# Causal masking of the intra-chunk decay matrix moved from the exponent to the score matrix, with small reordering of the block schedule

A Trainium2 kernel in raw Bass, reviewed for correctness before it was run.

## The reference

~~~python
import numpy as np
import jax
import jax.numpy as jnp
def _softmax(x, axis=-1):
    return jax.nn.softmax(x, axis=axis)
def _gelu(x):
    return jax.nn.gelu(x, approximate=True)
def _silu(x):
    return jax.nn.silu(x)
def _sigmoid(x):
    return jax.nn.sigmoid(x)
def _layernorm(x, axis=-1, eps=1e-05):
    m = jnp.mean(x, axis=axis, keepdims=True)
    v = jnp.var(x, axis=axis, keepdims=True)
    return (x - m) / jnp.sqrt(v + eps)
def _scatter_add(tgt, idx, src, axis=0):
    return tgt.at[idx].add(src)
def _segment_sum(src, seg, n):
    return jax.ops.segment_sum(src, seg, n)
kernel_name = 'mk_prb_d1_jaxref_r4_b65854'
def setup_inputs(seed: int=0):
    np.random.seed(seed)
    _w = jnp.asarray
    def _L0_attn_setup():
        import math
        import jax, jax.numpy as jnp
        import numpy as np
        D_MODEL = 512
        EXPAND = 2
        D_INNER = EXPAND * D_MODEL
        HEADDIM = 64
        NHEADS = D_INNER // HEADDIM
        D_STATE = 128
        CHUNK = 64
        D_CONV = 4
        NGROUPS = 1
        X_PROJ_DIM = D_INNER + NHEADS + 2 * NGROUPS * D_STATE
        BATCH, SEQLEN = (2, 1024)
        def segsum(x):
            T = x.shape[-1]
            cs = jnp.cumsum(x, axis=-1)
            ss = cs[..., :, None] - cs[..., None, :]
            mask = jnp.tril(jnp.ones((T, T), dtype=bool))
            return jnp.where(mask, ss, -jnp.inf)
        def ssd(X, A, B, C, block_len):
            b, l = (X.shape[0], X.shape[1])
            g = B.shape[2]
            h = X.shape[2] // g
            c = l // block_len
            X = X.astype(jnp.float32).reshape(b, c, block_len, g, h, HEADDIM)
            B = B.astype(jnp.float32).reshape(b, c, block_len, g, D_STATE)
            C = C.astype(jnp.float32).reshape(b, c, block_len, g, D_STATE)
            A = A.astype(jnp.float32).reshape(b, c, block_len, g, h)
            A = jnp.transpose(A, (0, 3, 4, 1, 2))
            A_cumsum = jnp.cumsum(A, axis=-1)
            L = jnp.exp(segsum(A))
            Y_diag = jnp.einsum('bclgn,bcsgn,bghcls,bcsghp->bclghp', C, B, L, X)
            decay_states = jnp.exp(A_cumsum[..., -1:] - A_cumsum)
            states = jnp.einsum('bclgn,bghcl,bclghp->bcghpn', B, decay_states, X)
            init = jnp.zeros_like(states[:, :1])
            states = jnp.concatenate([init, states], axis=1)
            chunk_A = jnp.pad(A_cumsum[..., -1], ((0, 0), (0, 0), (0, 0), (1, 0)))
            decay_chunk = jnp.exp(segsum(chunk_A))
            new_states = jnp.einsum('bghzc,bcghpn->bzghpn', decay_chunk, states)
            states, final_state = (new_states[:, :-1], new_states[:, -1])
            state_decay_out = jnp.exp(A_cumsum)
            Y_off = jnp.einsum('bclgn,bcghpn,bghcl->bclghp', C, states, state_decay_out)
            Y = (Y_diag + Y_off).reshape(b, l, g * h, HEADDIM)
            final_state = final_state.reshape(b, g * h, HEADDIM, D_STATE)
            return (Y, final_state)
        key = jax.random.key(seed)
        ks = jax.random.split(key, 8)
        s = 0.02
        u = jax.random.uniform(ks[6], (NHEADS,))
        dt0 = jnp.exp(u * (math.log(0.1) - math.log(0.001)) + math.log(0.001))
        inv_dt = dt0 + jnp.log(-jnp.expm1(-dt0))
        dt_std = NHEADS ** (-0.5)
        return {'x': jax.random.normal(ks[0], (BATCH, SEQLEN, D_MODEL), jnp.float32), 'in_proj_w': jax.random.normal(ks[1], (2 * D_INNER, D_MODEL), jnp.float32) * s, 'conv_w': jax.random.normal(ks[2], (D_INNER, D_CONV), jnp.float32) * s, 'conv_b': jnp.zeros((D_INNER,), jnp.float32), 'x_proj_w': jax.random.normal(ks[3], (X_PROJ_DIM, D_INNER), jnp.float32) * s, 'dt_proj_w': jax.random.uniform(ks[4], (NHEADS, NHEADS), jnp.float32, -dt_std, dt_std), 'dt_proj_b': inv_dt, 'A_log': jnp.log(jnp.arange(1, NHEADS + 1, dtype=jnp.float32)), 'D': jnp.ones((NHEADS,), jnp.float32), 'out_proj_w': jax.random.normal(ks[5], (D_MODEL, D_INNER), jnp.float32) * s}
    _L0_attn_in = _L0_attn_setup()
    def _L0_ffn_setup():
        import jax, jax.numpy as jnp
        import numpy as np
        EPS = 1e-08
        def _quantize(w):
            gamma = jnp.mean(jnp.abs(w))
            return jnp.clip(jnp.round(w / (gamma + EPS)), -1.0, 1.0)
        def _bitlinear(x, w):
            return jnp.matmul(x, _quantize(w).T)
        key = jax.random.key(seed)
        k1, k2, k3, k4 = jax.random.split(key, 4)
        d, h = (512, 1408)
        x = jax.random.normal(k1, (4, 512, d), dtype=jnp.float32)
        w1 = jax.random.normal(k2, (h, d), dtype=jnp.float32)
        w2 = jax.random.normal(k3, (h, d), dtype=jnp.float32)
        w3 = jax.random.normal(k4, (d, h), dtype=jnp.float32)
        return {'x': x, 'w1': w1, 'w2': w2, 'w3': w3}
    _L0_ffn_in = _L0_ffn_setup()
    _d = {'L0_attn_x': _L0_attn_in['x'], 'L0_attn_in_proj_w': _L0_attn_in['in_proj_w'], 'L0_attn_conv_w': _L0_attn_in['conv_w'], 'L0_attn_conv_b': _L0_attn_in['conv_b'], 'L0_attn_x_proj_w': _L0_attn_in['x_proj_w'], 'L0_attn_dt_proj_w': _L0_attn_in['dt_proj_w'], 'L0_attn_dt_proj_b': _L0_attn_in['dt_proj_b'], 'L0_attn_A_log': _L0_attn_in['A_log'], 'L0_attn_D': _L0_attn_in['D'], 'L0_attn_out_proj_w': _L0_attn_in['out_proj_w'], 'L0_ffn_w1': _L0_ffn_in['w1'], 'L0_ffn_w2': _L0_ffn_in['w2'], 'L0_ffn_w3': _L0_ffn_in['w3']}
    _x0 = _d['L0_attn_x']
    _d['L0_attn_x'] = jax.random.normal(jax.random.fold_in(jax.random.key(seed), 1), (2, 2048, 512), dtype=_x0.dtype)
    del _x0
    return _d
def reference(L0_attn_x, L0_attn_in_proj_w, L0_attn_conv_w, L0_attn_conv_b, L0_attn_x_proj_w, L0_attn_dt_proj_w, L0_attn_dt_proj_b, L0_attn_A_log, L0_attn_D, L0_attn_out_proj_w, L0_ffn_w1, L0_ffn_w2, L0_ffn_w3):
    def _L0_attn_ref(x, in_proj_w, conv_w, conv_b, x_proj_w, dt_proj_w, dt_proj_b, A_log, D, out_proj_w):
        import math
        import jax, jax.numpy as jnp
        import numpy as np
        D_MODEL = 512
        EXPAND = 2
        D_INNER = EXPAND * D_MODEL
        HEADDIM = 64
        NHEADS = D_INNER // HEADDIM
        D_STATE = 128
        CHUNK = 64
        D_CONV = 4
        NGROUPS = 1
        X_PROJ_DIM = D_INNER + NHEADS + 2 * NGROUPS * D_STATE
        BATCH, SEQLEN = (2, 1024)
        def segsum(x):
            T = x.shape[-1]
            cs = jnp.cumsum(x, axis=-1)
            ss = cs[..., :, None] - cs[..., None, :]
            mask = jnp.tril(jnp.ones((T, T), dtype=bool))
            return jnp.where(mask, ss, -jnp.inf)
        def ssd(X, A, B, C, block_len):
            b, l = (X.shape[0], X.shape[1])
            g = B.shape[2]
            h = X.shape[2] // g
            c = l // block_len
            X = X.astype(jnp.float32).reshape(b, c, block_len, g, h, HEADDIM)
            B = B.astype(jnp.float32).reshape(b, c, block_len, g, D_STATE)
            C = C.astype(jnp.float32).reshape(b, c, block_len, g, D_STATE)
            A = A.astype(jnp.float32).reshape(b, c, block_len, g, h)
            A = jnp.transpose(A, (0, 3, 4, 1, 2))
            A_cumsum = jnp.cumsum(A, axis=-1)
            L = jnp.exp(segsum(A))
            Y_diag = jnp.einsum('bclgn,bcsgn,bghcls,bcsghp->bclghp', C, B, L, X)
            decay_states = jnp.exp(A_cumsum[..., -1:] - A_cumsum)
            states = jnp.einsum('bclgn,bghcl,bclghp->bcghpn', B, decay_states, X)
            init = jnp.zeros_like(states[:, :1])
            states = jnp.concatenate([init, states], axis=1)
            chunk_A = jnp.pad(A_cumsum[..., -1], ((0, 0), (0, 0), (0, 0), (1, 0)))
            decay_chunk = jnp.exp(segsum(chunk_A))
            new_states = jnp.einsum('bghzc,bcghpn->bzghpn', decay_chunk, states)
            states, final_state = (new_states[:, :-1], new_states[:, -1])
            state_decay_out = jnp.exp(A_cumsum)
            Y_off = jnp.einsum('bclgn,bcghpn,bghcl->bclghp', C, states, state_decay_out)
            Y = (Y_diag + Y_off).reshape(b, l, g * h, HEADDIM)
            final_state = final_state.reshape(b, g * h, HEADDIM, D_STATE)
            return (Y, final_state)
        b, l, _ = x.shape
        xz = x @ in_proj_w.T
        x_branch, z_branch = jnp.split(xz, 2, axis=-1)
        xt = jnp.transpose(x_branch, (0, 2, 1))
        kern = conv_w[:, None, :]
        y = jax.lax.conv_general_dilated(xt, kern, window_strides=(1,), padding=[(D_CONV - 1, 0)], dimension_numbers=('NCH', 'OIH', 'NCH'), feature_group_count=D_INNER)
        x_branch = jnp.transpose(y + conv_b[None, :, None], (0, 2, 1))
        x_branch = jax.nn.silu(x_branch)
        proj = x_branch @ x_proj_w.T
        X = proj[..., :D_INNER].reshape(b, l, NHEADS, HEADDIM)
        dt = proj[..., D_INNER:D_INNER + NHEADS]
        Bm = proj[..., D_INNER + NHEADS:D_INNER + NHEADS + NGROUPS * D_STATE].reshape(b, l, NGROUPS, D_STATE)
        Cm = proj[..., D_INNER + NHEADS + NGROUPS * D_STATE:].reshape(b, l, NGROUPS, D_STATE)
        dt = jax.nn.softplus(dt @ dt_proj_w.T + dt_proj_b)
        A = -jnp.exp(A_log)
        X_scaled = X * dt[..., None]
        A_scaled = A[None, None, :] * dt
        Y, _ = ssd(X_scaled, A_scaled, Bm, Cm, CHUNK)
        Y = Y.astype(x.dtype)
        Y = Y + X * D[None, None, :, None]
        Y = Y.reshape(b, l, D_INNER)
        Y = Y * jax.nn.silu(z_branch)
        return Y @ out_proj_w.T
    def _L0_ffn_ref(x, w1, w2, w3):
        import jax, jax.numpy as jnp
        import numpy as np
        EPS = 1e-08
        def _quantize(w):
            gamma = jnp.mean(jnp.abs(w))
            return jnp.clip(jnp.round(w / (gamma + EPS)), -1.0, 1.0)
        def _bitlinear(x, w):
            return jnp.matmul(x, _quantize(w).T)
        x1 = _bitlinear(x, w1)
        x2 = _bitlinear(x, w2)
        hidden = jax.nn.sigmoid(x1) * x2
        return _bitlinear(hidden, w3)
    x = L0_attn_x
    xn = _layernorm(x, axis=-1)
    x = x + _L0_attn_ref(xn, L0_attn_in_proj_w, L0_attn_conv_w, L0_attn_conv_b, L0_attn_x_proj_w, L0_attn_dt_proj_w, L0_attn_dt_proj_b, L0_attn_A_log, L0_attn_D, L0_attn_out_proj_w) + _L0_ffn_ref(xn, L0_ffn_w1, L0_ffn_w2, L0_ffn_w3)
    return x
_drawn_inputs = setup_inputs
def setup_inputs(seed=0):
    import zlib
    import numpy as np
    out = dict(_drawn_inputs(seed))
    spreads = {'L0_attn_conv_b': (0.0, 0.1), 'L0_attn_D': (1.0, 0.2)}
    factors = {}
    for name, (base, spread) in spreads.items():
        noise = np.random.default_rng([zlib.crc32(name.encode()), seed]).standard_normal(out[name].shape)
        drawn = base * np.exp(spread * noise) if base else spread * noise
        out[name] = jnp.asarray(drawn.astype(out[name].dtype))
    for name, factor in factors.items():
        out[name] = (out[name] * factor).astype(out[name].dtype)
    return out
~~~

## The kernel before

This version passed the check below.

Parts that the change does not touch are left out, as marked.

~~~python
from contextlib import ExitStack
import numpy as np
import concourse.bass as bass
from concourse import mybir
ACT = mybir.ActivationFunctionType
ALU = mybir.AluOpType
F32 = mybir.dt.float32
F16 = mybir.dt.float16
BF16 = mybir.dt.bfloat16
FP8 = mybir.dt.float8e4
P = 128
DMA = 16
XN_SCALE = 2.0 ** 5
W_SCALE = 2.0 ** 8
CONV_SCALE = 2.0 ** 7
S_SCALE = 2.0 * CONV_SCALE
Y_SCALE = 2.0 ** 10
XDT_SCALE = 2.0 ** 10
M_SCALE = 2.0 ** 6
HID_SCALE = 2.0 * XN_SCALE
class Token:
    def __init__(self, stream, section, count):
        self.stream, self.section, self.count = stream, section, count
class Stream:
    def __init__(self, name, setup_sem, block_sem, step=1):
        self.name, self.sem, self.step = name, {"setup": setup_sem, "block": block_sem}, step
        self.counts = {"setup": 0, "first": 0, "loop": 0, "last": 0}
    def mark(self, section):
        self.counts[section] += self.step
        return Token(self, section, self.counts[section])
class Program:
    def __init__(self):
        self.queues = {}
        self.section = "setup"
        self.aside = False
    def step(self, engine, waits, issue, stream=None, apart=False):
        token = stream.mark("setup" if self.aside else self.section) if stream else None
        flat = []
        for w in waits:
            flat += w if isinstance(w, (list, tuple)) else [w]
        self.queues.setdefault((engine, self.section), []).append((flat, issue, token, apart))
        return token
    def play(self, engine, handle, section, block):
        reached = {}
        for waits, issue, token, apart in self.queues.get((engine, section), []):
            waited = False
            for t in waits:
                per = t.stream.counts["loop"]
                if t.section == "setup":
                    kind, level, value = "setup", t.count, t.count
                else:
                    kind = "block"
                    back = 0 if t.section == section else 1
                    level = t.count - back * per
                    value = block * per + level
# ... lines 56 to 59 left out
                waited = waited or kind == "block"
            if issue is None:
                continue
            if apart and waited:
                handle.sem_inc(self.passed, 1)
            made = issue(handle, block)
            if token is not None:
                kind = "setup" if token.section == "setup" else "block"
                made.then_inc(token.stream.sem[kind], token.stream.step)
class Slot:
    def __init__(self, program, buffer=None):
        self.program, self.buffer = program, buffer
        self.readers = []
    def take(self):
        assert self.readers is not None, "taken before its last user's readers are known"
        free, self.readers = self.readers, None
        return free
    def done(self, *tokens):
        self.readers = (self.readers or []) + list(tokens)
def mamba_ffn_block(nc, x, w_in, conv_w, conv_b, w_x, w_xdt, w_dt, dt_bias, a_log, d_skip, w_out,
                    w_ffn, ident, mask_neg, upper, cs_rows, cs_heads, out):
    batches, seqlen, dm = x.shape
    di = w_in.shape[1] // 2
    heads = w_dt.shape[0]
    hd = di // heads
    ns = (w_x.shape[1] - di) // 2
    fh = (w_ffn.shape[1]) // (3 * dm) * P
    tb = 512
    nb = batches * seqlen // tb
    span = tb // batches
    chunks = tb // P
    kd, ki, kf = dm // P, di // P, fh // P
    taps = conv_w.shape[2]
    halo = taps - 1
    half = 512
    halves = di // half
    hph = half // hd
    hpg = half // P
    assert batches == 2 and ns == P and chunks == 4 and dm == half and heads == 16
    pr = Program()
    ctx = ExitStack()
    with ctx:
        def sem(name):
            return ctx.enter_context(nc.semaphore(name))
        pr.passed = sem("passed")
        def stream(name, step=1):
            return Stream(name, sem(name + "_setup"), sem(name + "_blocks"), step)
        def sb(name, shape, dt=F32, where=ctx):
            return where.enter_context(nc.sbuf_tensor(name, shape, dt))
# ... lines 109 to 112 left out
        streams = [pe, act, dve, pool, *st_x, *st_res, *st_out]
        def on_pe(waits, issue, mark=True, apart=False):
            return pr.step("tensor", waits, issue, pe if mark else None, apart)
        def on_act(waits, issue):
            return pr.step("scalar", waits, issue, act)
        def on_dve(waits, issue, apart=False):
            return pr.step("vector", waits, issue, dve, apart)
        def on_pool(waits, issue, apart=False):
            return pr.step("gpsimd", waits, issue, pool, apart)
        def load(waits, issue, st):
            return pr.step("sync", waits, issue, st)
        win = [sb(f"win_{p}", [P, kd, 2 * di], F16) for p in ("hi", "lo")]
        wx = [sb(f"wx_{p}", [P, ki, w_x.shape[1]], F16) for p in ("hi", "lo")]
        wo = [sb(f"wo_{p}", [P, ki, dm], F16) for p in ("hi", "lo")]
        q12 = sb("q12", [P, 2, kd, fh], FP8)
        q3 = sb("q3", [P, kf, dm], FP8)
        idn = sb("idn", [P, P])
        idb = sb("idb", [P, P], BF16)
        neg = sb("neg", [P, half], BF16)
        upp = sb("upp", [P, P])
        ones = sb("ones", [P, P])
        csr = sb("csr", list(cs_rows.shape))
        csh = sb("csh", list(cs_heads.shape), BF16)
        cw = sb("cw", [P, ki, taps])
        cws = sb("cws", [P, ki])
        cb = sb("cb", [P, ki])
        w2 = [sb(f"w2_{p}", [P, ki, heads], F16) for p in ("hi", "lo")]
        dtb = sb("dtb", [P, heads])
        na = sb("na", [P, heads])
        dsk = sb("dsk", [P, heads])
        mhalf = sb("mhalf", [P, chunks])
        state = [sb(f"state{b}", [P, di]) for b in range(batches)]
        hal = sb("hal", [P, ki, batches, halo])
        banks = [Slot(pr, ctx.enter_context(nc.psum_tensor(f"bank{n}", [P, half], F32)))
# ... lines 147 to 163 left out
        arena_s, arena_b = Slot(pr), Slot(pr)
        gt = sb("gt", [P, chunks, P])
        gt_s = Slot(pr)
        sml = {n: sb(n, [P, chunks, heads]) for n in
               ("dtv", "dab", "du", "dz", "dq", "dp", "dt", "av", "cs", "ecs", "dst", "dec")}
        cs_k = 6 * heads
        ap6 = sb("ap6", [P, chunks, 6, heads])
# ... lines 171 to 189 left out
        def heads_over(v, h0, n, width):
            return v[:, h0:h0 + n].unsqueeze(2).to_broadcast([P, n, width])
        def by_head(v, width):
            return v.rearrange("p (h d) -> p h d", d=width)
        def rows(dram, c, block):
# ... lines 195 to 289 left out
        def body(first, last):
# ... lines 291 to 408 left out
            t_e1 = on_act([t_cs, sm_free], lambda e, _: e.activation(v["ecs"], banks[5].buffer[:, 0:w], ACT.Exp))
            t_e2 = on_act([], lambda e, _: e.activation(v["dec"], banks[5].buffer[:, w:2 * w], ACT.Exp))
            t_e3 = on_dve([t_cs, t_e2, sm_free], lambda e, _: e.tensor_copy(v["cs"], banks[5].buffer[:, 0:w]))
            t_e3 = on_dve([t_e3], lambda e, _: e.tensor_tensor(
                v["cs"], banks[5].buffer[:, w:2 * w], v["cs"], ALU.subtract))
            banks[5].done(t_e1, t_e2, t_e3)
            t_e3 = on_act([t_e3], lambda e, _: e.activation(v["dst"], v["cs"], ACT.Exp))
            decays = [t_e1, t_e2, t_e3, t_dtf]
            free = full[0].take() + full[1].take() + edc[0].take()
# ... lines 418 to 421 left out
            t_f = on_dve([t_cst, free], lambda e, _: e.tensor_copy(p1, sums))
            t_q = on_dve([t_f], lambda e, _: e.tensor_scalar(pp, p1, csr[:, 0:1], None, ALU.mult))
            t_f = on_dve([t_f], lambda e, _: e.tensor_tensor(rest, sums, p1, ALU.subtract))
            banks[6].done(t_f)
            t_f = on_dve([t_f], lambda e, _: e.tensor_copy(p2, rest))
            t_q = on_dve([t_f, t_q], lambda e, _: e.scalar_tensor_tensor(
                out=pp, in0=p2, scalar=csr[:, 1:2], in1=pp, op0=ALU.mult, op1=ALU.add))
            t_f = on_dve([t_f], lambda e, _: e.tensor_tensor(p3, rest, p2, ALU.subtract))
            t_q = on_dve([t_f, t_q], lambda e, _: e.scalar_tensor_tensor(
                out=pp, in0=p3, scalar=csr[:, 2:3], in1=pp, op0=ALU.mult, op1=ALU.add))
            t_csq = on_dve([t_q, sm_free], lambda e, _: e.tensor_scalar(
                csq[:], pp, csr[:, 5:6], csr[:, 6:7], ALU.mult, ALU.add))
            t_lhs = on_dve([t_q, sm_free], lambda e, _: e.tensor_scalar(
                lhs_cs[:], pp, csr[:, 3:4], csr[:, 4:5], ALU.mult, ALU.add))
            for sl in (full[0], full[1], edc[0]):
                sl.done(t_lhs)
            free = banks[2].take()
            for c in range(chunks):
                t_t = on_pe([t_bt, free], lambda e, _, c=c: e.transpose(
                    banks[2].buffer[:, c * P:(c + 1) * P], bt[:, c * P:(c + 1) * P], idn[:]),
                    mark=(c == chunks - 1))
            t_bk = on_act([t_t], lambda e, _: e.copy(btok, banks[2].buffer[:]))
            banks[2].done(t_bk)
            free = banks[3].take()
            for c in range(chunks):
                t_g = on_pe([t_ct, t_bt, free], lambda e, _, c=c: e.matmul(
                    banks[3].buffer[:, c * P:(c + 1) * P], bt[:, c * P:(c + 1) * P],
                    ct[:, c * P:(c + 1) * P], start=True, stop=True), mark=(c == chunks - 1))
            g_free = gt_s.take()
            t_gt = on_act([t_g, g_free], lambda e, _: e.copy(gt[:].rearrange("p c t -> p (c t)"), banks[3].buffer[:]))
            banks[3].done(t_gt)
            def project_x(u):
                c, hf = units[u]
                bx = banks[0]
                free = bx.take()
                n = 0
                for k in range(ki):
                    for a, b in split_passes(s_parts, wx):
                        n += 1
                        t_x = on_pe([free, s_ready[k]], lambda e, _, k=k, a=a, b=b, n=n: e.matmul(
                            bx.buffer[:], a[:, k, c * P:(c + 1) * P], b[:, k, hf * half:(hf + 1) * half],
                            start=(n == 1), stop=(n == 3 * ki)), mark=(n == 3 * ki))
                x_ = xs[u % 2]
                x_free = x_.take()
                t_xs = on_act([t_x, x_free], lambda e, _: e.mul(x_.buffer[:], bx.buffer[:], unscale))
                bx.done(t_xs)
                h0 = hf * hph
                d_free, e_free, p_free = xdt.take(), xst.take(), xdp_s.take()
                t_xd = on_dve([t_xs, t_dtf, d_free], lambda e, _: e.tensor_tensor(
                    by_head(xdt.buffer[:], hd), by_head(x_.buffer[:], hd),
                    heads_over(sml["dt"][:, c, :], h0, hph, hd), ALU.mult))
                t_sk = on_pool([t_xd], lambda e, _: e.tensor_tensor(
                    by_head(x_.buffer[:], hd), by_head(x_.buffer[:], hd),
                    heads_over(dsk[:], h0, hph, hd), ALU.mult))
                t_xe = on_pool([t_xd, decays, e_free], lambda e, _: e.tensor_tensor(
                    by_head(xst.buffer[:], hd), by_head(xdt.buffer[:], hd),
                    heads_over(sml["dst"][:, c, :], h0, hph, hd), ALU.mult))
                t_hi = on_act([t_xd, p_free], lambda e, _: e.mul(xdp[0][:], xdt.buffer[:], XDT_SCALE))
                t_lo = on_dve([t_hi, p_free], lambda e, _: e.scalar_tensor_tensor(
                    out=xdp[1][:], in0=xdt.buffer[:], scalar=XDT_SCALE, in1=xdp[0][:],
# ... lines 482 to 485 left out
            def spread_heads(u):
                if u >= len(units):
                    return
                c, hf = units[u]
                rhs = rhs_cs[u % 2]
                free = rhs.take()
                spread[u] = rhs, on_pool([t_csq, free], lambda e, _: e.tensor_tensor(
                    by_head(rhs.buffer[:], P),
                    csh[:, hf * hph:(hf + 1) * hph].unsqueeze(2).to_broadcast([cs_k, hph, P]),
                    csq[:, c * P:(c + 1) * P].unsqueeze(1).to_broadcast([cs_k, hph, P]), ALU.mult))
            def decay(u):
                c, hf = units[u]
                rhs, t_rhs = spread[u]
                out_ = []
                for g in range(hph // hpg):
                    bk, ed, md = banks[2 + g], edc[g], mdc[2 * (u % 2) + g]
                    free = bk.take()
                    on_pe([free, t_lhs, t_rhs], lambda e, _, g=g, bk=bk: e.matmul(
                        bk.buffer[:], lhs_cs[:, c * P:(c + 1) * P],
                        rhs.buffer[:, g * hpg * P:(g + 1) * hpg * P],
                        start=True, stop=False), mark=False)
                    t_a = on_pe([], lambda e, _, bk=bk: e.matmul(
                        bk.buffer[:], idb[:], neg[:], start=False, stop=True))
                    e_free, m_free = ed.take(), md.take()
                    t_e = on_act([t_a, e_free], lambda e, _, bk=bk, ed=ed: e.activation(
                        ed.buffer[:], bk.buffer[:], ACT.Exp))
                    bk.done(t_e)
                    t_m = on_dve([t_e, t_gt], lambda e, _, ed=ed: e.tensor_tensor(
                        by_head(ed.buffer[:], P), by_head(ed.buffer[:], P),
                        gt[:, c, :].unsqueeze(1).to_broadcast([P, hpg, P]), ALU.mult))
                    out_.append((ed, md, t_m, m_free))
                rhs.done(t_a)
                made = []
                for ed, md, t_m, m_free in out_:
                    t_hi = on_act([t_m, m_free], lambda e, _, ed=ed, md=md: e.mul(
                        md.buffer[:, 0, :], ed.buffer[:], M_SCALE))
                    made.append((md, on_dve([t_hi, m_free], lambda e, _, ed=ed, md=md: e.scalar_tensor_tensor(
                        out=md.buffer[:, 1, :], in0=ed.buffer[:], scalar=M_SCALE, in1=md.buffer[:, 0, :],
                        op0=ALU.mult, op1=ALU.subtract))))
                    ed.done(made[-1][1])
                return made, t_a
            def before_chunk(u):
                c, hf = units[u]
                b, h0, bo = c // (chunks // batches), hf * hph, banks[5]
                st = state[b][:, hf * half:(hf + 1) * half]
                free = bo.take()
                t_o = on_pe([free, state_ready[b][hf]], lambda e, _: e.matmul(
                    bo.buffer[:], ct[:, c * P:(c + 1) * P], st, start=True, stop=True))
                t_sd = on_pool([t_o, decays], lambda e, _: e.tensor_tensor(
                    by_head(st, hd), by_head(st, hd),
                    heads_over(sml["dec"][:, c, :], h0, hph, hd), ALU.mult))
                y_ = yac[u % 2]
                y_free = y_.take()
                t_1 = on_dve([t_o, decays, y_free], lambda e, _: e.tensor_tensor(
                    by_head(y_.buffer[:], hd), by_head(bo.buffer[:], hd),
                    heads_over(sml["ecs"][:, c, :], h0, hph, hd), ALU.mult))
                bo.done(t_1)
                return st, t_sd, y_, t_1
            def scan(u, mats, from_state):
                c, hf = units[u]
                b = c // (chunks // batches)
# ... lines 547 to 551 left out
                for h in range(hph):
                    md, t_m = mats[h // hpg]
                    for n, (a, v_) in enumerate(split_passes([md.buffer[:, q, :] for q in range(2)], xdp)):
                        t_y = on_pe([free, t_m, t_xp], lambda e, _, h=h, a=a, v_=v_, n=n: e.matmul(
                            by.buffer[:, h * hd:(h + 1) * hd], a[:, (h % hpg) * P:(h % hpg + 1) * P],
                            v_[:, h * hd:(h + 1) * hd], start=(n == 0), stop=(n == 2)),
# ... lines 558 to 580 left out
            def turn_y(u, t_4, y_):
# ... lines 582 to 585 left out
                for j in range(per):
                    t_t = on_pe([free, t_4], lambda e, _, j=j: e.transpose(
                        bk.buffer[:, j * P:(j + 1) * P], y_.buffer[:, j * P:(j + 1) * P], idn[:]),
                        mark=(j == per - 1))
                y_.done(t_t)
                ks = slice(hf * per, (hf + 1) * per)
                if hf == 0:
                    y_parts["free"], y_parts["ready"] = yt_s.take(), []
                src = bk.buffer[:].rearrange("p (k t) -> p k t", k=per)
                down = Y_SCALE / (2.0 * XN_SCALE * W_SCALE)
                t_hi = on_act([t_t, y_parts["free"]], lambda e, _: e.mul(yt[0][:, ks, :], src, down))
                t_lo = on_dve([t_hi, y_parts["free"]], lambda e, _: e.scalar_tensor_tensor(
                    out=yt[1][:, ks, :], in0=src, scalar=down, in1=yt[0][:, ks, :],
                    op0=ALU.mult, op1=ALU.subtract))
                bk.done(t_hi, t_lo)
                y_parts["ready"] += [t_hi, t_lo]
            attn = {}
            def project_out(c):
# ... lines 604 to 607 left out
                for k in range(ki):
                    for a, b in split_passes(yt, wo):
                        n += 1
                        t_p = on_pe([free, y_ready] if n == 1 else [], lambda e, _, k=k, a=a, b=b, n=n: e.matmul(
                            bk.buffer[:], a[:, k, :], b[:, k, :], start=(n == 1), stop=(n == 3 * ki)),
                            mark=(n == 3 * ki))
                yt_s.done(t_p)
                r = res[c]
                free = r.take()
                landed = load([free], lambda e, blk: e.dma_start(r.buffer[:], rows(x, c, blk)), st_res[c])
                t_r = on_dve([t_p, landed], lambda e, _: e.scalar_tensor_tensor(
                    out=r.buffer[:], in0=bk.buffer[:], scalar=1.0 / (Y_SCALE * W_SCALE), in1=r.buffer[:],
                    op0=ALU.mult, op1=ALU.add))
                bk.done(t_r)
                attn[c] = t_r
            state_ready = [[[made["state", b, hf]] for hf in range(halves)] for b in range(batches)]
            spread_heads(0)
            spread_heads(1)
            project_x(0)
            project_z(1)
            mats, t_arg = decay(0)
            spread_heads(2)
            done_y = None
            for u in range(len(units)):
                here = mats
                old = before_chunk(u)
                aside(beside[u][0])
                if u:
                    turn_y(*done_y)
                if u + 1 < len(units):
                    mats, t_arg = decay(u + 1)
                aside(beside[u][1])
                t_4, y_, t_scan = scan(u, here, old)
                aside(beside[u][2])
                done_y = (u, t_4, y_)
                if u + 1 < len(units):
# ... lines 644 to 651 left out
                spread_heads(u + 3)
            small_s.done(t_4, t_scan[0], t_arg)
            gt_s.done(t_4)
            for b in range(batches):
# ... lines 656 to 687 left out
            def ffn_parts(m):
                fl, t_f = mids[m]
                hid_free = [s_free, b_free if (m + 1) * 2 * tb > after_s else []]
                hid_free = hid_free[0] + hid_free[1]
                t_hi = on_act([t_f, hid_free], lambda e, _: e.copy(hid[:, m, 0, :], fl.buffer[:]))
                t_lo = on_dve([t_hi, hid_free], lambda e, _: e.tensor_tensor(
                    hid[:, m, 1, :], fl.buffer[:], hid[:, m, 0, :], ALU.subtract))
                fl.done(t_lo)
                h_ready.append(t_lo)
            weights_ready("ffn")
            between, x_tok = ([], []) if last else norm(1)
            for m in range(kf):
                if m:
# ... lines 701 to 704 left out
                if m == 1:
                    project_out(units[-1][0])
                if m >= 1 and between:
                    between.pop(0)()
            while between:
                between.pop(0)()
            if not last:
                made["xt"] = turn(x_tok, t_2)
            ffn_parts(kf - 1)
            behind = []
            def next_branch(m):
                if m < ki:
                    behind.append((m, *x_branch(m, made["xt"])))
                if m:
                    silu(*behind.pop(0))
            following = [] if last else [[0], [1], [2], [3], [4], [5, 6], [7], []]
            for c in range(chunks):
                bk = banks[c]
                free = bk.take()
                n = 0
                for m in range(kf):
                    if m == kf // 2 and not last:
                        for tile in following[2 * c]:
                            next_branch(tile)
                    for p in range(2):
                        n += 1
                        t_p = on_pe([free, h_ready[m]], lambda e, _, m=m, p=p, c=c, bk=bk, n=n: e.matmul(
                            bk.buffer[:], hid[:, m, p, c * P:(c + 1) * P], q3[:, m, :],
                            start=(n == 1), stop=(n == 2 * kf)), mark=(n == 2 * kf), apart=True)
                r = res[c]
                t_r = on_dve([t_p, attn[c]], lambda e, _, r=r, bk=bk: e.scalar_tensor_tensor(
# ... lines 736 to 739 left out
                r.done(stored)
                if not last:
                    for tile in following[2 * c + 1]:
                        next_branch(tile)
            if not last:
                next_branch(ki)
            arena_s.done(t_p)
            arena_b.done(t_p)
        st_ident, st_taps, st_small = (stream(n, DMA) for n in ("ident", "taps", "small"))
        t_idn = load([], lambda e, _: e.dma_start(idn[:], ident), st_ident)
        t_half = on_pool([], lambda e, _: e.memset(mhalf[:], -0.5))
        steps, x_tok = norm(0, [t_half])
        for step in steps:
            step()
        wdt = sb("wdt", [heads, heads])
        for dst, src in ((cw, conv_w), (cb, conv_b), (wdt, w_dt)):
            t_taps = load([], lambda e, _, dst=dst, src=src: e.dma_start(dst[:], src), st_taps)
        t_clear = [on_pool([], lambda e, _, b=b: e.memset(state[b][:], 0.0)) for b in range(batches)]
        t_clear.append(on_pool([], lambda e, _: e.memset(hal[:], 0.0)))
        t_one = on_pool([], lambda e, _: e.memset(ones[:], 1.0))
        for b in range(batches):
            for hf in range(halves):
# ... lines 762 to 766 left out
        arena_s.take(), arena_b.take()
        def split(ring, n, src, hi, lo):
            buf, s, st = ring[n % len(ring)]
            buf = buf[:, 0:src.shape[1]]
            landed = load(s.take(), lambda e, _: e.dma_start(buf, src), st)
            t_hi = on_act([landed], lambda e, _: e.activation(hi, buf, ACT.Copy, scale=W_SCALE))
            t_lo = on_dve([landed, t_hi], lambda e, _: e.scalar_tensor_tensor(
                out=lo, in0=buf, scalar=W_SCALE, in1=hi, op0=ALU.mult, op1=ALU.subtract))
            s.done(t_hi, t_lo)
            return t_lo
        pieces = []
        for cols in (slice(0, di), slice(di, 2 * di)):
            for k in range(kd):
                pieces.append((w_in[k * P:(k + 1) * P, cols], win[0][:, k, cols], win[1][:, k, cols]))
        for n in range(kd):
            t_win = split(stage, n, *pieces[n])
        made["xt"] = turn(x_tok, [])
        for n in range(kd, 2 * kd):
            t_win_z = split(stage, n, *pieces[n])
        t_cws = on_dve([t_taps], lambda e, _: e.tensor_scalar(
            cws[:], cw[:, :, taps - 1], CONV_SCALE / (XN_SCALE * W_SCALE), None, ALU.mult))
        t_cw = on_dve([t_cws], lambda e, _: e.tensor_scalar(cw[:], cw[:], CONV_SCALE, None, ALU.mult))
        t_cb = on_dve([t_taps], lambda e, _: e.tensor_scalar(cb[:], cb[:], CONV_SCALE, None, ALU.mult))
        for dst, src in ((neg, mask_neg), (upp, upper), (csr, cs_rows), (csh, cs_heads)):
            t_small = load([], lambda e, _, dst=dst, src=src: e.dma_start(dst[:], src), st_small)
        for dst, src in ((dtb, dt_bias), (na, a_log), (dsk, d_skip)):
            t_small = load([], lambda e, _, dst=dst, src=src: e.dma_start(
                dst[:], src.unsqueeze(0).to_broadcast([P, heads])), st_small)
        free = full[0].take() + full[1].take()
        for n in range(halves):
            t_small = load(free, lambda e, _, n=n: e.dma_start(
                full[n].buffer[0:heads, :], w_xdt[:, n * half:(n + 1) * half]), st_small)
        for name in ("scalar", "vector"):
            pr.step(name, [t_taps, t_cws, t_cw, t_cb], None)
        pr.step("tensor", [t_win], None)
        behind = []
        for m in range(ki + 1):
            if m < ki:
                behind.append((m, *x_branch(m, made["xt"], t_clear)))
                t_wx = split(stage, 2 * kd + m, w_x[m * P:(m + 1) * P, :], wx[0][:, m, :], wx[1][:, m, :])
            if m:
                silu(*behind.pop(0))
        arena_s.done(*[t for _, s, _ in stage for t in s.readers])
        arena_b.done(*[t for _, s, _ in stage for t in s.readers])
        t_exp = on_act([t_small], lambda e, _: e.activation(na[:], na[:], ACT.Exp))
        t_na = on_dve([t_exp], lambda e, _: e.tensor_scalar(na[:], na[:], -1.0, None, ALU.mult))
        t_idb = on_dve([t_idn], lambda e, _: e.tensor_copy(idb[:], idn[:]))
        free = banks[1].take()
        per = half // P
        for k in range(ki):
            t_w2 = on_pe([t_taps, t_small, free], lambda e, _, k=k: e.matmul(
                banks[1].buffer[:, k * heads:(k + 1) * heads],
                full[k // per].buffer[0:heads, k % per * P:(k % per + 1) * P], wdt[:],
                start=True, stop=True))
        full[0].done(t_w2)
        full[1].done(t_w2)
        flat = [w[:].rearrange("p k h -> p (k h)") for w in w2]
        t_hi = on_act([t_w2], lambda e, _: e.activation(
            flat[0], banks[1].buffer[:, 0:ki * heads], ACT.Copy, scale=W_SCALE))
        t_w2 = on_dve([t_hi], lambda e, _: e.scalar_tensor_tensor(
            out=flat[1], in0=banks[1].buffer[:, 0:ki * heads], scalar=W_SCALE, in1=flat[0],
            op0=ALU.mult, op1=ALU.subtract))
        banks[1].done(t_hi, t_w2)
        for name in ("tensor", "scalar", "vector", "gpsimd"):
            pr.step(name, [t_small, t_na, t_idb, t_one], None)
        pr.step("tensor", [t_win_z], None)
        prepared = {"wx": [t_wx, t_w2]}
        fcols = kd * fh
        pieces_per = fcols // half
        asum = sb("asum", [P, 3, pieces_per])
        tsum, gam, thr, nthr = (sb(n, [P, 3]) for n in ("tsum", "gam", "thr", "nthr"))
        below = Slot(pr, sb("below", [P, half], BF16))
        assert fcols % half == 0
        preparation = []
        early_ring = [(r.buffer[:], r, stream(f"early{n}", DMA)) for n, r in enumerate(res)]
        late_ring = [(r.buffer[:], r, stream(f"late{n}", DMA)) for n, r in enumerate((*full, res[3]))]
        rings = [st for ring in (early_ring, late_ring) for _, _, st in ring]
        def magnitudes(n):
            j, i = divmod(n, pieces_per)
            buf, s, st = early_ring[n % len(early_ring)]
            landed = load(s.take(), lambda e, _: e.dma_start(
                buf, w_ffn[:, n * half:(n + 1) * half]), st)
            t = on_act([landed], lambda e, _: e.activation(
                buf, buf, ACT.Abs, accum_out=asum[:, j, i:i + 1]))
            s.done(t)
            prepared["sums"] = t
        def thresholds():
            t = on_dve([prepared["sums"]], lambda e, _: e.reduce_sum(tsum[:], asum[:], mybir.AxisListType.X))
            free = banks[7].take()
            t = on_pe([t, free], lambda e, _: e.matmul(
                banks[7].buffer[:, 0:3], ones[:], tsum[:], start=True, stop=True))
            t = on_dve([t], lambda e, _: e.tensor_scalar(
                gam[:], banks[7].buffer[:, 0:3], 1.0 / (dm * fh), 1e-8, ALU.mult, ALU.add))
            banks[7].done(t)
            on_dve([t], lambda e, _: e.tensor_scalar(thr[:], gam[:], 0.5, None, ALU.mult))
            prepared["thr"] = on_dve([t], lambda e, _: e.tensor_scalar(nthr[:], gam[:], -0.5, None, ALU.mult))
        q_flat = [q12[:, 0].rearrange("p k n -> p (k n)"), q12[:, 1].rearrange("p k n -> p (k n)"),
                  q3[:].rearrange("p k n -> p (k n)")]
        def ternary(n):
            j, i = divmod(n, pieces_per)
            buf, s, st = late_ring[(n + ki) % len(late_ring)]
            landed = load(s.take(), lambda e, _: e.dma_start(
                buf, w_ffn[:, n * half:(n + 1) * half]), st)
            q = q_flat[j][:, i * half:(i + 1) * half]
            t = on_dve([prepared["thr"], landed, below.take()], lambda e, _: e.tensor_scalar(
                below.buffer[:], buf, nthr[:, j:j + 1], None, ALU.is_lt))
# ... lines 873 to 887 left out
        pr.section = "first"
        body(True, False)
        assert not preparation
        pr.section = "loop"
        body(False, False)
        pr.section = "last"
        body(False, True)
        for s in streams:
            assert s.counts["first"] == s.counts["loop"]
        finals = [Token(s, "last", s.counts["last"]) for s in st_out]
        pr.step("sync", finals, None)
        block = ctx.enter_context(nc.Block())
        def emit(name):
            def run(eng):
                pr.play(name, eng, "setup", 0)
                pr.play(name, eng, "first", 0)
                with eng.Fori(1, nb - 1) as i:
                    pr.play(name, eng, "loop", i)
                pr.play(name, eng, "last", nb - 1)
            return run
        block.tensor(emit("tensor"))
# ... lines 909 to 912 left out
def kernel(**inputs):
    import concourse.bacc as bacc
    from concourse.bass_utils import run_bass_kernel_spmd
    def get(name):
        return np.asarray(inputs[name])
    def tiles(w):
        n, k = w.shape
        return np.ascontiguousarray(w.T.reshape(k // P, P, n).transpose(1, 0, 2).reshape(P, -1))
    heads = 16
    w_x = get("L0_attn_x_proj_w")
    di = w_x.shape[1]
    cw = get("L0_attn_conv_w")
    ki = cw.shape[0] // P
    bf16 = np.dtype("bfloat16")
    s_, l_ = np.arange(P)[:, None], np.arange(P)[None, :]
    mask_neg = np.tile(np.where(l_ < s_, -1e30, 0.0), (1, 4)).astype(bf16)
    upper = (s_ <= l_).astype(np.float32)
    row = np.arange(6 * heads)
    part, second = row // heads % 3, row >= 3 * heads
    cs_rows = np.stack([part == 0, part == 1, part == 2, -1.0 * ~second, second, second, ~second],
                       axis=1).astype(np.float32)
    cs_heads = (row[:, None] % heads == np.arange(heads)).astype(bf16)
    arrays = {
        "x": get("L0_attn_x"),
        "w_in": np.ascontiguousarray(get("L0_attn_in_proj_w").T),
        "conv_w": np.ascontiguousarray(cw.reshape(ki, P, -1).transpose(1, 0, 2)),
        "conv_b": np.ascontiguousarray(get("L0_attn_conv_b").reshape(ki, P).T),
        "w_x": np.ascontiguousarray(np.concatenate([w_x[:di], w_x[di + heads:]]).T),
        "w_xdt": np.ascontiguousarray(w_x[di:di + heads]),
        "w_dt": np.ascontiguousarray(get("L0_attn_dt_proj_w").T),
        "dt_bias": get("L0_attn_dt_proj_b"),
        "a_log": get("L0_attn_A_log"),
        "d_skip": get("L0_attn_D"),
        "w_out": np.ascontiguousarray(get("L0_attn_out_proj_w").T),
        "w_ffn": np.concatenate([tiles(get(f"L0_ffn_w{n}")) for n in (1, 2, 3)], axis=1),
        "ident": np.eye(P, dtype=np.float32),
        "mask_neg": mask_neg,
        "upper": upper,
        "cs_rows": cs_rows,
        "cs_heads": cs_heads,
    }
    nc = bacc.Bacc("TRN2", target_bir_lowering=False, num_devices=1, dynamic_dma_scratch_size=1024)
    args = [nc.dram_tensor(n, a.shape, mybir.dt.from_np(a.dtype), kind="ExternalInput").ap()
            for n, a in arrays.items()]
    out = nc.dram_tensor("out", arrays["x"].shape, F32, kind="ExternalOutput").ap()
    mamba_ffn_block(nc, *args, out)
    return run_bass_kernel_spmd(nc, [arrays], core_ids=[0]).results[0]["out"]
~~~

## The change

The decay step used a second PE matmul per bank to add -1e30 to the exponent of every non-causal position before the Exp. This version drops that matmul together with its bf16 identity and mask. Instead the B·C score tile is multiplied once per block by the upper-triangular matrix `upp` as it leaves PSUM, and each exponential is capped at 1.0 in the same vector instruction that multiplies it by the masked scores. The first `decay(0)` is issued before `project_z(1)`, and one next-block input tile moves earlier in the down-projection, to even out engine load.

~~~diff
--- before.py
+++ after.py
@@ -76,9 +76,9 @@
         return free
     def done(self, *tokens):
         self.readers = (self.readers or []) + list(tokens)
 def mamba_ffn_block(nc, x, w_in, conv_w, conv_b, w_x, w_xdt, w_dt, dt_bias, a_log, d_skip, w_out,
-                    w_ffn, ident, mask_neg, upper, cs_rows, cs_heads, out):
+                    w_ffn, ident, upper, cs_rows, cs_heads, out):
     batches, seqlen, dm = x.shape
     di = w_in.shape[1] // 2
     heads = w_dt.shape[0]
     hd = di // heads
@@ -126,10 +126,8 @@
         wo = [sb(f"wo_{p}", [P, ki, dm], F16) for p in ("hi", "lo")]
         q12 = sb("q12", [P, 2, kd, fh], FP8)
         q3 = sb("q3", [P, kf, dm], FP8)
         idn = sb("idn", [P, P])
-        idb = sb("idb", [P, P], BF16)
-        neg = sb("neg", [P, half], BF16)
         upp = sb("upp", [P, P])
         ones = sb("ones", [P, P])
         csr = sb("csr", list(cs_rows.shape))
         csh = sb("csh", list(cs_heads.shape), BF16)
@@ -447,9 +445,11 @@
                 t_g = on_pe([t_ct, t_bt, free], lambda e, _, c=c: e.matmul(
                     banks[3].buffer[:, c * P:(c + 1) * P], bt[:, c * P:(c + 1) * P],
                     ct[:, c * P:(c + 1) * P], start=True, stop=True), mark=(c == chunks - 1))
             g_free = gt_s.take()
-            t_gt = on_act([t_g, g_free], lambda e, _: e.copy(gt[:].rearrange("p c t -> p (c t)"), banks[3].buffer[:]))
+            t_gt = on_dve([t_g, g_free], lambda e, _: e.tensor_tensor(
+                gt[:], by_head(banks[3].buffer[:], P), upp[:].unsqueeze(1).to_broadcast([P, chunks, P]),
+                ALU.mult))
             banks[3].done(t_gt)
             def project_x(u):
                 c, hf = units[u]
                 bx = banks[0]
@@ -499,21 +499,20 @@
                 out_ = []
                 for g in range(hph // hpg):
                     bk, ed, md = banks[2 + g], edc[g], mdc[2 * (u % 2) + g]
                     free = bk.take()
-                    on_pe([free, t_lhs, t_rhs], lambda e, _, g=g, bk=bk: e.matmul(
+                    t_a = on_pe([free, t_lhs, t_rhs], lambda e, _, g=g, bk=bk: e.matmul(
                         bk.buffer[:], lhs_cs[:, c * P:(c + 1) * P],
                         rhs.buffer[:, g * hpg * P:(g + 1) * hpg * P],
-                        start=True, stop=False), mark=False)
-                    t_a = on_pe([], lambda e, _, bk=bk: e.matmul(
-                        bk.buffer[:], idb[:], neg[:], start=False, stop=True))
+                        start=True, stop=True))
                     e_free, m_free = ed.take(), md.take()
                     t_e = on_act([t_a, e_free], lambda e, _, bk=bk, ed=ed: e.activation(
                         ed.buffer[:], bk.buffer[:], ACT.Exp))
                     bk.done(t_e)
-                    t_m = on_dve([t_e, t_gt], lambda e, _, ed=ed: e.tensor_tensor(
-                        by_head(ed.buffer[:], P), by_head(ed.buffer[:], P),
-                        gt[:, c, :].unsqueeze(1).to_broadcast([P, hpg, P]), ALU.mult))
+                    t_m = on_dve([t_e, t_gt], lambda e, _, ed=ed: e.scalar_tensor_tensor(
+                        out=by_head(ed.buffer[:], P), in0=by_head(ed.buffer[:], P), scalar=1.0,
+                        in1=gt[:, c, :].unsqueeze(1).to_broadcast([P, hpg, P]),
+                        op0=ALU.min, op1=ALU.mult))
                     out_.append((ed, md, t_m, m_free))
                 rhs.done(t_a)
                 made = []
                 for ed, md, t_m, m_free in out_:
@@ -623,10 +622,10 @@
             state_ready = [[[made["state", b, hf]] for hf in range(halves)] for b in range(batches)]
             spread_heads(0)
             spread_heads(1)
             project_x(0)
+            mats, t_arg = decay(0)
             project_z(1)
-            mats, t_arg = decay(0)
             spread_heads(2)
             done_y = None
             for u in range(len(units)):
                 here = mats
@@ -716,9 +715,9 @@
                 if m < ki:
                     behind.append((m, *x_branch(m, made["xt"])))
                 if m:
                     silu(*behind.pop(0))
-            following = [] if last else [[0], [1], [2], [3], [4], [5, 6], [7], []]
+            following = [] if last else [[0], [1], [2], [3], [4, 5], [6], [7], []]
             for c in range(chunks):
                 bk = banks[c]
                 free = bk.take()
                 n = 0
@@ -786,9 +785,9 @@
         t_cws = on_dve([t_taps], lambda e, _: e.tensor_scalar(
             cws[:], cw[:, :, taps - 1], CONV_SCALE / (XN_SCALE * W_SCALE), None, ALU.mult))
         t_cw = on_dve([t_cws], lambda e, _: e.tensor_scalar(cw[:], cw[:], CONV_SCALE, None, ALU.mult))
         t_cb = on_dve([t_taps], lambda e, _: e.tensor_scalar(cb[:], cb[:], CONV_SCALE, None, ALU.mult))
-        for dst, src in ((neg, mask_neg), (upp, upper), (csr, cs_rows), (csh, cs_heads)):
+        for dst, src in ((upp, upper), (csr, cs_rows), (csh, cs_heads)):
             t_small = load([], lambda e, _, dst=dst, src=src: e.dma_start(dst[:], src), st_small)
         for dst, src in ((dtb, dt_bias), (na, a_log), (dsk, d_skip)):
             t_small = load([], lambda e, _, dst=dst, src=src: e.dma_start(
                 dst[:], src.unsqueeze(0).to_broadcast([P, heads])), st_small)
@@ -809,9 +808,8 @@
         arena_s.done(*[t for _, s, _ in stage for t in s.readers])
         arena_b.done(*[t for _, s, _ in stage for t in s.readers])
         t_exp = on_act([t_small], lambda e, _: e.activation(na[:], na[:], ACT.Exp))
         t_na = on_dve([t_exp], lambda e, _: e.tensor_scalar(na[:], na[:], -1.0, None, ALU.mult))
-        t_idb = on_dve([t_idn], lambda e, _: e.tensor_copy(idb[:], idn[:]))
         free = banks[1].take()
         per = half // P
         for k in range(ki):
             t_w2 = on_pe([t_taps, t_small, free], lambda e, _, k=k: e.matmul(
@@ -827,9 +825,9 @@
             out=flat[1], in0=banks[1].buffer[:, 0:ki * heads], scalar=W_SCALE, in1=flat[0],
             op0=ALU.mult, op1=ALU.subtract))
         banks[1].done(t_hi, t_w2)
         for name in ("tensor", "scalar", "vector", "gpsimd"):
-            pr.step(name, [t_small, t_na, t_idb, t_one], None)
+            pr.step(name, [t_small, t_na, t_one], None)
         pr.step("tensor", [t_win_z], None)
         prepared = {"wx": [t_wx, t_w2]}
         fcols = kd * fh
         pieces_per = fcols // half
@@ -924,9 +922,8 @@
     cw = get("L0_attn_conv_w")
     ki = cw.shape[0] // P
     bf16 = np.dtype("bfloat16")
     s_, l_ = np.arange(P)[:, None], np.arange(P)[None, :]
-    mask_neg = np.tile(np.where(l_ < s_, -1e30, 0.0), (1, 4)).astype(bf16)
     upper = (s_ <= l_).astype(np.float32)
     row = np.arange(6 * heads)
     part, second = row // heads % 3, row >= 3 * heads
     cs_rows = np.stack([part == 0, part == 1, part == 2, -1.0 * ~second, second, second, ~second],
@@ -945,9 +942,8 @@
         "d_skip": get("L0_attn_D"),
         "w_out": np.ascontiguousarray(get("L0_attn_out_proj_w").T),
         "w_ffn": np.concatenate([tiles(get(f"L0_ffn_w{n}")) for n in (1, 2, 3)], axis=1),
         "ident": np.eye(P, dtype=np.float32),
-        "mask_neg": mask_neg,
         "upper": upper,
         "cs_rows": cs_rows,
         "cs_heads": cs_heads,
     }
~~~

## The check

The check is the build for the chip, then a run in the instruction-level simulator with its race detector on. The run must end, and the outputs must be finite and agree with the reference within bounds. The ways it can end:

A. it passes
B. a data race: two accesses to the same memory (SBUF, PSUM or DRAM) that nothing orders, a PSUM bank conflict among them
C. a semaphore race: a wait that different increments can meet, or an increment or clear that is not ordered with a wait and can change what the wait sees
D. deadlock or hang: instructions wait on each other for ever, whether the build finds the cycle, the simulator stops, or the run times out
E. NaN or inf turns up in an output or on the way
F. wrong values: finite, but they differ from the reference by more than the check allows
G. a read of memory that was never written or still holds another tile's data, or an access out of bounds
H. the build refuses the kernel: no space, an operand or instruction that the hardware rules do not allow, or a check of the builder such as low-precision accumulation
I. the chip stops the program with an error

## The review, before the run

**Overflow in the unmasked Exp (least trusted).** For l < s the exponent is now positive: the sum of |A|·dt over up to 127 steps, because the scan chunk is P = 128.
- |A| reaches 16. The bias puts dt at roughly 0.001 to 0.1, and the projected term adds only a few hundredths to its argument.
- The ceiling is about 16·0.1·127 ≈ 203, while fp32 exp overflows near 88.7. A head needs |A|·dt above about 0.70, which is plausible for some of heads 8 to 16.
- So `ed` may briefly hold +inf. The next instruction is `op0=ALU.min, op1=ALU.mult` with `scalar=1.0`, giving min(inf, 1) = 1 and then 1·0 = 0. A plain multiply would have given inf·0 = NaN.
- Nothing else reads `ed` before `t_m`, since `t_hi` waits on `t_m`. The output stays finite. The remaining danger is a simulator that rejects any non-finite intermediate.
- A NaN would need inf − inf in the exponent matmul, but its inputs are finite bf16 parts.

**Mask orientation.** The score matmul has `bt` stationary and `ct` moving, so rows are s and columns are l. `upper = (s_ <= l_)` keeps exactly the entries that the old `l_ < s_` mask did not kill. The diagonal is kept. On kept entries the exponent is at most 0 up to rounding, so the cap changes nothing material.

**`gt` and bank 3.** `t_gt` moves from ACT to DVE.
- It waits on `t_g` (PE, last of four) and `g_free`. `banks[3].done(t_gt)` then makes `decay` g=1 wait for the DVE read before PE overwrites the bank.
- `t_m` still waits on `t_gt`, so the same-engine read after write has a semaphore.
- Reuse in the next block waits on `t_4`, which follows all the scans and hence all the `t_m` reads.
- Only one input is in PSUM. The Trainium skill's "PSUM — Partial Sum Buffer" allows VectorE one such tensor.
- `upp` is loaded under `t_small`, and the vector queue waits on that before "first".

**Decay matmul.** It is now `start=True, stop=True` over the whole 512-column bank and is itself marked, so `t_a` covers the only write. `rhs.done(t_a)` takes g=1's token, which follows g=0 in PE order. `t_arg` still protects `lhs_cs`.

**Removed `idb`/`neg`.**
- `t_idb` was the DVE step right after `t_na`, so waiting on `t_na` loses one increment that nobody needs.
- `idn` is already read by setup's `turn(x_tok, [])`, issued before `idb` was ever made. Its ordering with the load therefore cannot have rested on `t_idb`.
- `st_small` falls from 9 loads to 8. `t_small` is the last token, so the wait value falls from 144 to 128 with it.
- `mask_neg` leaves the dict and the parameter list at the same position, so positional arguments still line up.

**Counts per trip.** PE marks are unchanged, ACT loses one and DVE gains one, identically in first, loop and last. The first/loop equality assertion holds, and `block * per + level` stays consistent.

**Reordering.**
- `decay(0)` needs `spread[0]`, `t_lhs`, `t_gt`, banks 2/3, `edc` and `mdc[0..1]`, all available before `project_z(1)`. Banks and `edc` are released inside `decay`.
- `spread_heads(2)` still follows `decay(0)`, so `rhs_cs[0]` has its readers.
- Every wait names a token emitted earlier or in the previous block, so in-order queues cannot form a cycle.

**`following`.** Tiles 0 to 7 keep their order and `behind` still pairs each silu with the previous tile. Tile 5 now runs while bank 2 is held. A clash would trip the `Slot.take` assertion, but tiles 0, 2, 4 and 7 already run in the middle of a down-projection.

**Operand forms.** `scalar_tensor_tensor` gets [P, 4, 128] operands with a zero-step middle dim on `in1`: two free dims, start partition 0, fp32. The output coincides exactly with `in0`.

**Memory.** SBUF use shrinks by 1280 bytes per partition.

Chances: A 0.73, B 0.03, C 0.01, D 0.01, E 0.15, F 0.03, G 0.01, H 0.03, I 0.00.

Forecast: A.

## The result

The version produced NaN or inf.

~~~text
NonfiniteError: dt.float32@bank3_set:[[512, 128], [1, 512]]_acted has 1770 nonfinite elements, 2.7008056640625%
~~~

## The repair

A later version passed the same check. Against the failing version:

~~~diff
--- before.py
+++ after.py
@@ -490,34 +490,37 @@
                 rhs = rhs_cs[u % 2]
                 free = rhs.take()
                 spread[u] = rhs, on_pool([t_csq, free], lambda e, _: e.tensor_tensor(
                     by_head(rhs.buffer[:], P),
                     csh[:, hf * hph:(hf + 1) * hph].unsqueeze(2).to_broadcast([cs_k, hph, P]),
                     csq[:, c * P:(c + 1) * P].unsqueeze(1).to_broadcast([cs_k, hph, P]), ALU.mult))
             def decay(u):
                 c, hf = units[u]
                 rhs, t_rhs = spread[u]
-                out_ = []
+                out_, mid = [], []
                 for g in range(hph // hpg):
                     bk, ed, md = banks[2 + g], edc[g], mdc[2 * (u % 2) + g]
                     free = bk.take()
                     t_a = on_pe([free, t_lhs, t_rhs], lambda e, _, g=g, bk=bk: e.matmul(
                         bk.buffer[:], lhs_cs[:, c * P:(c + 1) * P],
                         rhs.buffer[:, g * hpg * P:(g + 1) * hpg * P],
                         start=True, stop=True))
                     e_free, m_free = ed.take(), md.take()
                     t_e = on_act([t_a, e_free], lambda e, _, bk=bk, ed=ed: e.activation(
-                        ed.buffer[:], bk.buffer[:], ACT.Exp))
+                        ed.buffer[:], bk.buffer[:], ACT.Relu, scale=-1.0))
                     bk.done(t_e)
-                    t_m = on_dve([t_e, t_gt], lambda e, _, ed=ed: e.scalar_tensor_tensor(
-                        out=by_head(ed.buffer[:], P), in0=by_head(ed.buffer[:], P), scalar=1.0,
-                        in1=gt[:, c, :].unsqueeze(1).to_broadcast([P, hpg, P]),
-                        op0=ALU.min, op1=ALU.mult))
+                    mid.append((ed, md, t_e, m_free))
+                for ed, md, t_e, m_free in mid:
+                    t_e = on_act([t_e], lambda e, _, ed=ed: e.activation(
+                        ed.buffer[:], ed.buffer[:], ACT.Exp, scale=-1.0))
+                    t_m = on_dve([t_e, t_gt], lambda e, _, ed=ed: e.tensor_tensor(
+                        by_head(ed.buffer[:], P), by_head(ed.buffer[:], P),
+                        gt[:, c, :].unsqueeze(1).to_broadcast([P, hpg, P]), ALU.mult))
                     out_.append((ed, md, t_m, m_free))
                 rhs.done(t_a)
                 made = []
                 for ed, md, t_m, m_free in out_:
                     t_hi = on_act([t_m, m_free], lambda e, _, ed=ed, md=md: e.mul(
                         md.buffer[:, 0, :], ed.buffer[:], M_SCALE))
                     made.append((md, on_dve([t_hi, m_free], lambda e, _, ed=ed, md=md: e.scalar_tensor_tensor(
                         out=md.buffer[:, 1, :], in0=ed.buffer[:], scalar=M_SCALE, in1=md.buffer[:, 0, :],
                         op0=ALU.mult, op1=ALU.subtract))))
~~~

## Which parts matter

Each of these was run through the same check:

- only the part of the repair at lines 499 to 499 (from `out_ = []`) of the failing version: produced NaN or inf, as before

## Why

**The fault.** The failing version exponentiates positions that it masks only afterwards. The old code ran a second matmul, `idb[:], neg[:], start=False, stop=True`, which added -1e30 to every entry with l < s before the Exp. The change removes that matmul. The Exp now reads the raw exponent:

`ed.buffer[:], bk.buffer[:], ACT.Exp))`

For l < s the exponent is a difference of cumulative sums with the positive sign. It equals |A|·dt summed over s − l steps, with up to 127 steps in a chunk of P = 128. fp32 exp passes its largest finite value near 88.7.

The protection, `op0=ALU.min, op1=ALU.mult` with `scalar=1.0`, is in the next instruction, on another engine. By then the Exp has already produced +inf. The simulator tests the activation's own result and stops there.

**The message.** It names `bank3_set` with 128 × 512 elements and the suffix `_acted`, read here as the result of an activation on bank 3. In `decay`, bank 3 is g = 1, since `bk, ed, md = banks[2 + g], edc[g], ...`. 1770 of 65536 is the printed 2.7008 %.

1770 is also 59·60/2, the number of pairs in one 128 × 128 block with s − l ≥ 69. That fits a single head overflowing from distance 69 on, with |A|·dt near 1.29 per step. Bank 3 holds heads 4–7 or 12–15 (|A| 5–8 or 13–16). With dt near its drawn ceiling of 0.1, only the second group reaches 1.29. This is an inference from the count. No run prints the head.

**The repair.** Two activations replace the one Exp.
- The first is `ed.buffer[:], bk.buffer[:], ACT.Relu, scale=-1.0))`, which gives max(−x, 0).
- The second is `ed.buffer[:], ed.buffer[:], ACT.Exp, scale=-1.0))`, which gives exp(min(x, 0)).

The exponential's argument is never positive, so its result is at most about 1. The cap now stands before the Exp. This removes the infinity itself and does not hide it from the checker. In exact arithmetic min(exp(x), 1) and exp(min(x, 0)) are the same number, so the intended result is unchanged.

**Lines that do not cure.**
- `out_, mid = [], []` alone was run and produced NaN or inf as before. It only creates the list that the new loop needs.
- The return to `tensor_tensor` with `ALU.mult` follows from the repair: once the cap sits before the Exp, the vector-side min is redundant.
- Splitting the work into a Relu loop and an Exp loop is not needed for finiteness by reading. A single loop with both activations is not run.
- `bk.done(t_e)` now takes the Relu token, so the bank is released before the Exp. That concerns scheduling and not the fault.

The other parts of the failing change stay in the version that passed: the masked `gt` on the vector engine, `decay(0)` before `project_z(1)`, the new `following` list, and the dropped `idb`, `neg` and `mask_neg`. With the argument capped before the Exp, the version without the `neg` matmul passes.

**Not settled.** The evidence does not show which unit or block stopped first: the message names neither, and `units` is among the lines left out. Nor does it show whether the failing version's final output would have agreed with the reference had the run been allowed to continue.

## On a chip

By the code, probably only the checker objects: `min` with 1.0 would turn +inf into 1, and `gt` is 0 at those positions, so the product would be 0 before anything else reads `ed`. This rests on reading the code and was not run. Nothing shown states how the vector engine's min treats an infinity, or what ScalarE's Exp returns for a finite input past the overflow point.

## The review in hindsight

The review found the cause and ranked it first, but chose another letter. It wrote "So `ed` may briefly hold +inf" and then "The output stays finite. The remaining danger is a simulator that rejects any non-finite intermediate." The check's own option E reads "in an output or on the way", so that danger was the question itself, and the min one instruction later could not answer it.

The second slip was to leave the overflow at "plausible for some of heads 8 to 16". The inputs allow a number. dt0 is log-uniform between 0.001 and 0.1, and a head overflows over 127 steps when |A|·dt exceeds about 0.70. From the bias alone that has a chance of 3 % at |A| = 8, rising to 18 % at |A| = 16. Over these nine heads, the chance of at least one overflow is about two in three, against the 0.15 given to E.

Its findings on mask orientation, the `gt` ordering and the reordering are consistent with the later run, in which those lines stay and pass.

## What to carry to other kernels

When a mask moves from before an exponential to after it, bound the exponent at the masked positions with the real input ranges and compare it with 88.7 for fp32. A min in a later instruction does not undo an infinity that an earlier instruction wrote where intermediates are checked, and a plain multiply of that infinity by zero gives NaN in IEEE arithmetic whether they are checked or not. Where the kept entries have exponents of at most 0, as they do here up to rounding, put the cap on the argument, as the passing version does with a Relu on the negated exponent before the Exp.
